# A change to a kernel

A Trainium2 kernel in Tile for eight cores. Each change is traced through the code before it is run; then its result is given, and at the end why.

## The inputs

From the reference program:

~~~python
kernel_name = 'mk_adaln_attn_ffn_d1_seqx_r4_7d7228'
~~~

The reference program's inputs, by name, type and shape, before any split over the cores:

~~~text
x: bfloat16 [4, 512, 256]
cond_512: bfloat16 [4, 128]
L0_cond_down_project: bfloat16 [256, 64]
L0_cond_down_gamma: bfloat16 [128, 64]
L0_cond_down_beta: bfloat16 [128, 64]
L0_cond_up_project: bfloat16 [64, 256]
L0_cond_up_gamma: bfloat16 [128, 256]
L0_cond_up_beta: bfloat16 [128, 256]
L0_attn_Wp: bfloat16 [256, 40]
L0_attn_bp: bfloat16 [40]
L0_attn_Wv: bfloat16 [256, 256]
L0_attn_Wo: bfloat16 [256, 256]
L0_cond2_W_dec: bfloat16 [128, 7710]
L0_cond2_b_dec: bfloat16 [7710]
L0_cond2_V: bfloat16 [30, 256]
L0_ffn_gate_w: bfloat16 [8, 256]
L0_ffn_expert_w: bfloat16 [8, 256, 256]
~~~

## The kernel

This version passes the check below.

~~~python
import numpy as np
import ml_dtypes
import concourse.bass as bass
import concourse.tile as tile
from concourse import mybir
from concourse.replica_groups import get_cc_xor_peer_info
BF = mybir.dt.bfloat16
F32 = mybir.dt.float32
U32 = mybir.dt.uint32
ACT = mybir.ActivationFunctionType
ALU = mybir.AluOpType
AX = mybir.AxisListType
NEG = -30000.0
ARMS = 128
def input_shard_spec():
    return {
        "x": (("core_a", "core_b"), None, None),
        "L0_ffn_expert_w": (("core_a", "core_b", "hbm"), None, None),
    }
def _features():
    a = np.zeros((128, 4, 128), np.float32)
    for g in range(4):
        for hh in range(2):
            h = 2 * g + hh
            f = 0
            for depth in range(1, 6):
                for node in range(1 << depth):
                    for j in range(depth):
                        bit = (node >> (depth - 1 - j)) & 1
                        row = h * 5 + j + (0 if bit else 40)
                        a[row, g, hh * 64 + f] = 1.0
                    f += 1
    return a.reshape(128, 512)
def _masks():
    i = np.arange(128)[:, None]
    j = np.arange(128)[None, :]
    out = np.zeros((128, 2, 2, 128), np.float32)
    for h in range(2):
        out[:, h, 0, :] = np.where(j <= i, 0.0, NEG)
        out[:, h, 1, :] = np.where((j <= i) if h else (j < i), 0.0, NEG)
    return out.reshape(128, 512)
def kernel(tc, ins, outs):
    nc = tc.nc
    bf = ml_dtypes.bfloat16
    x, cond = ins["x"], ins["cond_512"]
    out = outs[0]
    iota = np.arange(8, dtype=np.float32)[None, :].repeat(128, 0)
    spread_cols = np.zeros((128, 128), np.float32)
    for n in range(72):
        spread_cols[n if n < 32 else n - 16 if n < 64 else n - 32, n] = 1.0
    cst_np = np.concatenate([_features(), _masks(), iota, spread_cols], axis=1)
    idn_d = nc.inline_tensor(np.eye(128, dtype=np.float32).astype(bf), name="idn_d")
    cst_d = nc.inline_tensor(cst_np.astype(bf), name="cst_d")
    with (
        tc.sbuf_pool(name="w", bufs=1) as W,
        tc.sbuf_pool(name="pt", bufs=8) as PTP,
        tc.sbuf_pool(name="sm", bufs=4) as SM,
        tc.sbuf_pool(name="mx", bufs=16) as MX,
        tc.psum_pool(name="pa", bufs=3) as PA,
        tc.psum_pool(name="pb", bufs=2) as PB,
        tc.psum_pool(name="px", bufs=1) as PX,
        tc.psum_pool(name="pc", bufs=2) as PC,
    ):
        def pa(shape, dt=F32):
            return PA.tile(shape, dt, name="pa_t", tag="pa_t")
        def px(shape, dt=F32):
            return PX.tile(shape, dt, name="px_t", tag="px_t")
        def pb(shape, dt=F32):
            return PB.tile(shape, dt, name="pb_t", tag="pb_t")
        def pc(shape, dt=F32):
            return PC.tile(shape, dt, name="ctx", tag="ctx")
        with tc.manual_schedule():
            nc.scalar.preload_act_table_set("natural_log_exp_and_others")
            x_sb = W.tile([128, 2, 2, 256], BF, name="x_sb")
            xv = x[0].rearrange("(hf p par) d -> p hf par d", hf=2, par=2)
            ident_t = W.tile([128, 128], BF, name="ident_t")
            ident = ident_t[:]
            cT = W.tile([128, 4], BF, name="cT")
            gd = W.tile([128, 2, 64], BF, name="gd")
            dp = W.tile([128, 2, 64], BF, name="dp")
            wc = W.tile([128, 2, 336], BF, name="wc")
            gu = W.tile([128, 2, 256], BF, name="gu")
            up = W.tile([128, 256], BF, name="up")
            bpt = W.tile([80, 1], BF, name="bpt")
            feat = W.tile([80, 512], BF, name="feat")
            cst = W.tile([128, 648], BF, name="cst")
            wd = W.tile([128, 1088], BF, name="wd")
            we = W.tile([128, 2, 256], BF, name="we")
            vg = W.tile([128, 256], BF, name="vg")
            bd = W.tile([128, 188], BF, name="bd")
            wo = W.tile([128, 2, 256], BF, name="wo")
            V = nc.vector
            S = nc.scalar
            P = nc.gpsimd
            SP = nc.sync
            T = nc.tensor
            junk = W.tile([128, 512], BF, name="junk")
            def flat(k):
                return ins[k].rearrange("(t p) h -> p t h", p=128)
            V.memset(junk[:], 0.0)
            V.memset(vg[:], 0.0)
            V.memset(wd[:, 990:1088], 0.0)
            SP.dma_start(out=dp[:], in_=flat("L0_cond_down_project"))
            S.dma_start(out=cT[:], in_=cond.rearrange("b c -> c b"))
            SP.dma_start(out=x_sb[:, 0], in_=xv[:, 0])
            S.dma_start(out=ident, in_=idn_d[:, :])
            SP.dma_start(out=gu[:, 1, :], in_=ins["L0_cond_up_beta"][:, :])
            S.dma_start(out=up[0:64, :], in_=ins["L0_cond_up_project"][:, :])
            SP.dma_start(out=wc[:, :, 0:40], in_=flat("L0_attn_Wp"))
            SP.dma_start(out=x_sb[:, 1], in_=xv[:, 1])
            P.dma_start(out=gd[:, 0, :], in_=ins["L0_cond_down_gamma"][:, :])
            P.dma_start(out=gd[:, 1, :], in_=ins["L0_cond_down_beta"][:, :])
            P.dma_start(out=gu[:, 0, :], in_=ins["L0_cond_up_gamma"][:, :])
            bpv = ins["L0_attn_bp"].rearrange("(p o) -> p o", o=1)
            P.dma_start(out=bpt[0:40, :], in_=bpv)
            P.dma_start(out=bpt[40:80, :], in_=bpv)
            P.dma_start(out=vg[0:30, :], in_=ins["L0_cond2_V"][:, :])
            P.dma_start(out=vg[32:40, :], in_=ins["L0_ffn_gate_w"][:, :])
            P.dma_start(out=wd[:, 960:990], in_=ins["L0_cond2_W_dec"][:, 7680:7710])
            SP.dma_start(out=wc[:, :, 80:336], in_=flat("L0_attn_Wv"))
            SP.dma_start(out=feat[:], in_=cst_d[0:80, 0:512])
            SP.dma_start(out=we[:], in_=ins["L0_ffn_expert_w"][0].rearrange("(t p) h -> p t h", p=128))
            pid_a = S.partition_id()
            wdv = ins["L0_cond2_W_dec"][:, 0:7680].rearrange("m (j i k) -> m j i k", j=2, k=30)
            S.dma_start(out=wd[:, 0:960].rearrange("m (j i k) -> m j i k", j=2, k=30), in_=wdv[:, :, bass.ds(pid_a * 16, 16), :])
            SP.dma_start(out=cst[:], in_=cst_d[:, 512:1160])
            pid_s = SP.partition_id()
            bdv = ins["L0_cond2_b_dec"][0:7680].rearrange("(j i k) -> i j k", j=2, k=30)
            V.memset(bd[:], 0.0)
            SP.dma_start(out=bd[0:16, 0:60].rearrange("i (j k) -> i j k", j=2), in_=bdv[bass.ds(pid_s * 16, 16), :, :])
            P.dma_start(out=bd[0:1, 60:90], in_=ins["L0_cond2_b_dec"][7680:7710].rearrange("(o k) -> o k", o=1))
            SP.dma_start(out=wo[:], in_=flat("L0_attn_Wo"))
            iot = cst[:, 512:520]
            idp = cst[:, 520:648]
            pid_v = V.partition_id()
            bsel = V.snap(pid_v // 2)
            hsel = V.snap(pid_v % 2)
            wdb = W.tile([128, 2, 128], BF, name="wdb")
            V.memset(wdb[:, :, 64:128], 0.0)
            V.memset(up[64:128, :], 0.0)
            ones = W.tile([128, 128], BF, name="ones")
            V.memset(ones[:], 1.0)
            mk = W.tile([128, 512], BF, name="mk")
            V.memset(mk[:, 0:256], 0.0)
            sgn = W.tile([80, 1], F32, name="sgn")
            V.memset(sgn[:], -1.0)
            V.memset(sgn[0:40], 1.0)
            uul = W.tile([128, 40], BF, name="uul")
            V.memset(uul[:], 0.0)
            vgT = W.tile([128, 2, 128], BF, name="vgT")
            V.memset(vgT[:, :, 72:128], 0.0)
            isx = W.tile([128, 40], BF, name="isx")
            V.memset(isx[:], 0.0)
            va = W.tile([128, 4, 8, 33], BF, name="va")
            V.memset(va[:, :, :, 32:33], 1.0)
            uT = W.tile([128, 4, 160], BF, name="uT")
            V.memset(uT[:], 0.0)
            qz = W.tile([128, 2, 4, 2, 128], BF, name="qz")
            V.memset(qz[:, 1], 0.0)
            P.memset(qz[:, 0], 0.0)
            pid_g = P.partition_id()
            wrm = pc([128, 512])
            def warm(n, cols=512):
                for _ in range(n):
                    T.matmul(wrm[:, 0:cols], lhsT=junk[:, 0:128], rhs=junk[:, 0:cols], start=True, stop=True)
            xT = W.tile([128, 2, 4, 128], BF, name="xT")
            def transpose_x(hf, copies=(V.tensor_copy, S.copy)):
                for dt, pp in ((0, pa), (1, pb)):
                    p = pp([128, 2, 128], BF)
                    for t in range(2):
                        T.transpose(p[:, t], x_sb[:, hf, t, dt * 128 : dt * 128 + 128], ident)
                    copies[dt](xT[:, dt, 2 * hf : 2 * hf + 2], p[:])
            def xTs(dt, hf):
                return xT[:, dt, 2 * hf : 2 * hf + 2].rearrange("p t q -> p (t q)")
            act = W.tile([128, 4, 128], BF, name="act")
            actf = act[:].rearrange("p t q -> p (t q)")
            zv = W.tile([80, 2, 256], F32, name="zv")
            ze = W.tile([80, 2, 256], F32, name="ze")
            lp = W.tile([80, 2, 256], BF, name="lp")
            def down(hf):
                p = pa([128, 256])
                for dt in range(2):
                    T.matmul(p[:], lhsT=wdb[:, dt], rhs=xTs(dt, hf), start=dt == 0, stop=dt == 1)
                return p
            def path_x(hf):
                zp = pa([128, 256])
                for dt in range(2):
                    T.matmul(zp[0:80], lhsT=wc[:, dt, 0:80], rhs=xTs(dt, hf), start=dt == 0, stop=False)
                return zp
            def path_act(hf, zp):
                T.matmul(zp[0:80], lhsT=ww[:, 0:80], rhs=actf[:, hf * 256 : hf * 256 + 256], start=False, stop=True)
                V.tensor_scalar(zv[:, hf], zp[0:80], bias[:], -40.0, ALU.add, ALU.max)
            def exp_path(hf):
                S.activation(ze[:, hf], zv[:, hf], ACT.Exp, scale=-1.0)
            def log_path(hf):
                S.activation(lp[:, hf], ze[:, hf], ACT.Ln, bias=1.0)
            c_col = W.tile([128, 1], BF, name="c_col")
            wdn = W.tile([128, 2, 64], F32, name="wdn")
            ug = W.tile([128, 2], F32, name="ug")
            ub = W.tile([128, 2], BF, name="ub")
            upT = W.tile([128, 2, 128], BF, name="upT")
            wg = W.tile([128, 2, 336], BF, name="wg")
            bias = W.tile([80, 1], F32, name="bias")
            def up_weights(n0, n1):
                p = pb([128, n1 - n0])
                for dt in range(2):
                    T.matmul(p[:], lhsT=ub[:, dt : dt + 1].broadcast_to([128, 128]), rhs=wc[:, dt, n0:n1], start=dt == 0, stop=False)
                for dt in range(2):
                    T.matmul(p[:], lhsT=upT[:, dt], rhs=wg[:, dt, n0:n1], start=False, stop=dt == 1)
                V.tensor_copy(ww[:, n0:n1], p[:])
            ww = W.tile([128, 336], BF, name="ww")
            def values_x(hf, p, tt):
                for dt in range(2):
                    T.matmul(p[:, tt], lhsT=xT[:, dt, 2 * hf + tt], rhs=wc[:, dt, 80:336], start=tt + dt == 0, stop=False, skip_group_check=True)
            def values_act(hf, p, tt):
                T.matmul(p[:, tt], lhsT=act[:, 2 * hf + tt], rhs=ww[:, 80:336], start=False, stop=True, skip_group_check=True)
            def values_out(hf, p, copy):
                copy(va[:, 2 * hf : 2 * hf + 2, :, 0:32], p[:].rearrange("p t (h e) -> p t h e", h=8))
            fs = [W.tile([128, 4, 2, 128], BF, name=f"f{hf}") for hf in range(2)]
            def features(hf, gp, copies=True, pool=pa):
                p = pool([128, 2, 256])
                for gg in range(2):
                    g = 2 * gp + gg
                    T.matmul(p[:, gg], lhsT=feat[:, g * 128 : g * 128 + 128], rhs=lp[:, hf], start=True, stop=True)
                S.activation(fs[hf][:, 2 * gp : 2 * gp + 2].rearrange("p g t q -> p g (t q)"), p[:], ACT.Exp, scale=-1.0)
                if copies:
                    queries(hf, gp, P.tensor_copy, hsel_g)
            def queries(hf, gp, copy, sel):
                for hh in range(2):
                    r = hh * 64
                    copy(
                        qz[r : r + 62, hf, 2 * gp : 2 * gp + 2, hh], fs[hf][r : r + 62, 2 * gp : 2 * gp + 2, bass.ds(sel, 1), :].rearrange("p g o q -> p (g o) q")
                    )
            hsel_g = P.snap(pid_g % 2)
            weT = W.tile([128, 2, 2, 128], BF, name="weT")
            bb = W.tile([16, 2, 416], BF, name="bb")
            def gate_basis():
                p = px([128, 2, 72])
                for ht in range(2):
                    T.matmul(p[:, ht], lhsT=vg[:, ht * 128 : ht * 128 + 128], rhs=idp[:, 0:72], start=ht == 0, stop=True, skip_group_check=True)
                V.tensor_copy(vgT[:, :, 0:72], p[:])
            def gate_project():
                p = px([128, 8])
                for ht in range(2):
                    T.matmul(p[:], lhsT=vgT[:, ht], rhs=vgT[:, ht, 64:72], start=ht == 0, stop=ht == 1)
                S.copy(isx[0:30, 32:40], p[0:30])
            def expert_transpose():
                p = px([128, 2, 2, 128], BF)
                for ht in range(2):
                    for ft in range(2):
                        T.transpose(p[:, ht, ft], we[:, ft, ht * 128 : ht * 128 + 128], ident)
                V.tensor_copy(weT[:], p[:])
            def decode_u(p, i0, i1):
                for i in range(i0, min(i1, 32)):
                    T.matmul(p[:, i, :], lhsT=wd[:, 30 * i : 30 * i + 128], rhs=cT[:], start=i == 0, stop=False, skip_group_check=True)
                if i1 > 32:
                    T.matmul(p[:, 32, 0:1], lhsT=wd[:, 960:1088], rhs=c_col[:], start=False, stop=False, skip_group_check=True)
            def decode_bias(p):
                for jj in range(2):
                    T.matmul(
                        p[:, 16 * jj : 16 * jj + 16, :], lhsT=bd[:, 30 * jj : 30 * jj + 128], rhs=ident[:, 0:16].unsqueeze(2).broadcast_to([128, 16, 4]),
                        start=False, stop=False, skip_group_check=True,
                    )
                T.matmul(p[:, 32, :], lhsT=bd[:, 60:188], rhs=ident[:, 0:1].broadcast_to([128, 4]), start=False, stop=True, skip_group_check=True)
                V.tensor_copy(uT[:, :, 0:33], p[:].rearrange("k i b -> k b i"))
            def finish_u():
                p = px([128, 9, 40])
                for j in range(2):
                    for b in range(4):
                        T.matmul(p[:, 4 * j + b], lhsT=uT[:, b, 16 * j : 16 * j + 128], rhs=isx[:], start=j + b == 0, stop=True, skip_group_check=True)
                T.matmul(p[:, 8], lhsT=uT[:, 0, 32:160], rhs=isx[:], start=False, stop=True, skip_group_check=True)
                S.copy(bb[:, :, 0:160].rearrange("p j (b k) -> p j b k", b=4), p[0:16, 0:8].rearrange("p (j b) k -> p j b k", j=2))
                S.copy(uul[0:1, :], p[0:1, 8])
            def finish_g():
                p = pc([128, 256])
                for ht in range(2):
                    T.matmul(p[:], lhsT=vgT[:, ht], rhs=weT[:, ht].rearrange("p a b -> p (a b)"), start=ht == 0, stop=False)
                T.matmul(p[:], lhsT=idp, rhs=vg[:], start=False, stop=True)
                for j in range(2):
                    S.copy(bb[:, j, 160:416], p[32 * j : 32 * j + 16])
            warm(5)
            V.tensor_copy(c_col[:], cT[:, bass.ds(bsel, 1)])
            warm(2, 128)
            pg0 = pb([128, 64])
            T.matmul(pg0[:], lhsT=c_col[:].broadcast_to([128, 128]), rhs=gd[:, 0], start=True, stop=True)
            warm(1, 256)
            pg1 = px([128, 64])
            T.matmul(pg1[:], lhsT=c_col[:].broadcast_to([128, 128]), rhs=gd[:, 1], start=True, stop=True)
            V.tensor_tensor(wdn[:], dp[:], pg0[:].unsqueeze(1).broadcast_to([128, 2, 64]), ALU.mult)
            V.tensor_tensor(wdb[:, :, 0:64], wdn[:], pg1[:].unsqueeze(1).broadcast_to([128, 2, 64]), ALU.add)
            transpose_x(0)
            pq = px([128, 2, 2])
            for k in range(2):
                for dt in range(2):
                    T.matmul(pq[:, k, dt : dt + 1], lhsT=gu[:, k, dt * 128 : dt * 128 + 128], rhs=c_col[:], start=True, stop=True)
            V.tensor_copy(ug[:], pq[:, 0])
            V.tensor_copy(ub[:], pq[:, 1])
            V.tensor_scalar(wc[:, :, 40:80], wc[:, :, 0:40], -1.0, None, ALU.mult)
            for dt in range(2):
                V.tensor_scalar(wg[:, dt, 0:80], wc[:, dt, 0:80], ug[:, dt : dt + 1], None, ALU.mult)
            warm(1, 256)
            pu = pb([128, 2, 128], BF)
            for dt in range(2):
                T.transpose(pu[:, dt, :], up[:, dt * 128 : dt * 128 + 128], ident)
            S.copy(upT[:], pu[:])
            d0 = down(0)
            S.activation(actf[:, 0:256], d0[:], ACT.Relu)
            z0 = path_x(0)
            up_weights(0, 80)
            transpose_x(1, (S.copy, V.tensor_copy))
            V.tensor_tensor(bias[:], bpt[:], sgn[:], ALU.mult)
            for dt in range(2):
                P.tensor_scalar(wg[:, dt, 80:336], wc[:, dt, 80:336], ug[:, dt : dt + 1], 0.0, ALU.mult, ALU.add)
            xo = W.tile([128, 2, 256], BF, name="xo")
            P.tensor_copy(xo[:].unsqueeze(2), x_sb[:, :, bass.ds(hsel_g, 1), :])
            xTo = W.tile([128, 2, 2, 128], BF, name="xTo")
            for hf in range(2):
                P.tensor_copy(xTo[:, :, hf], xT[:, :, 2 * hf : 2 * hf + 2][:, :, bass.ds(hsel_g, 1)].rearrange("p d o q -> p (d o) q"))
            path_act(0, z0)
            d1 = down(1)
            S.activation(actf[:, 256:512], d1[:], ACT.Relu)
            z1 = path_x(1)
            v0 = pc([128, 2, 256])
            values_x(0, v0, 0)
            exp_path(0)
            log_path(0)
            path_act(1, z1)
            exp_path(1)
            up_weights(80, 336)
            expert_transpose()
            V.tensor_copy(mk[:, 256:512].unsqueeze(1), cst[:, 0:512].rearrange("p (h k) -> p h k", h=2)[:, bass.ds(hsel, 1)])
            V.tensor_copy(isx[0:30, 0:32], ident[0:30, 0:32])
            features(0, 0, False)
            log_path(1)
            features(0, 1, False)
            values_x(0, v0, 1)
            for tt in range(2):
                values_act(0, v0, tt)
            values_out(0, v0, S.copy)
            hsel_a = S.snap(pid_a % 2)
            bbr = W.tile([128, 2, 416], BF, name="bbr")
            recvs = [W.tile([128, 4, 2, 256], BF, name=f"recv{qt}") for qt in range(2)]
            with tc.collective(replica_groups=[list(range(8))], shared_outs=[bbr[:], recvs[0][:], recvs[1][:]], sems=3) as cc:
                st = {}
                ctxs = {}
                def ctx_tile(qt, half):
                    if (qt, half) not in ctxs:
                        ctxs[qt, half] = PC.tile([128, 8 if qt == 0 else 4, 33], F32, name="ctx", tag="ctx")
                        if qt == 0:
                            ctxs[0, 1] = ctxs[0, 0]
                    return ctxs[qt, half]
                def score(qt, g, by, heads=(0, 1)):
                    if qt == 0:
                        p = pa([128, 2, 256])
                        for hh in range(2):
                            T.matmul(p[:, hh], lhsT=qz[:, 0, g, hh], rhs=fs[0][:, g].rearrange("p t q -> p (t q)"), start=True, stop=True)
                        ss = {0: p[:, 0], 1: p[:, 1]}
                    else:
                        ss = {}
                        for hh in heads:
                            p = pa([128, 512])
                            for hf in range(2):
                                T.matmul(p[:, hf * 256 : hf * 256 + 256], lhsT=qz[:, 1, g, hh], rhs=fs[hf][:, g].rearrange("p t q -> p (t q)"), start=True, stop=True)
                            ss[hh] = p[:]
                    m0 = 256 if qt == 0 else 0
                    for hh in heads:
                        mx = MX.tile([128, 1], F32, name="mx")
                        jk = PTP.tile([128, 512], BF, name="jk")
                        V.tensor_tensor_reduce(out=jk[:, m0:512], in0=ss[hh], in1=mk[:, m0:512], scale=-0.2, scalar=1e30, op0=ALU.add, op1=ALU.min, accum_out=mx[:])
                        st["jk", qt, g, hh] = jk, mx
                    for hh in heads:
                        if by[hh] is not None:
                            shift(qt, g, hh, by[hh])
                def shift(qt, g, hh, by):
                    jk, mx = st["jk", qt, g, hh]
                    m0 = 256 if qt == 0 else 0
                    jm = st[qt, g, hh] = PTP.tile([128, 512], BF, name="jm")
                    by.tensor_scalar(jm[:, m0:512], jk[:, m0:512], -1.0, mx[:], ALU.mult, ALU.add)
                def probs(qt, g, hh=None):
                    tp = pb([128, 4, 128])
                    pt = PTP.tile([128, 4, 128], BF, name="pt")
                    hs = range(2) if hh is None else (hh,)
                    n = 4 // len(hs)
                    for i, h in enumerate(hs):
                        jm = st[qt, g, h]
                        for t in range(n):
                            k = 128 * (4 - n + t)
                            T.matmul(tp[:, i * n + t], lhsT=jm[:, k : k + 128], rhs=ident, start=i + t == 0, stop=True, skip_group_check=True)
                    S.activation(pt[:], tp[:], ACT.Exp)
                    for i, h in enumerate(hs):
                        st["pt", qt, g, h] = pt[:, i * n : i * n + n]
                def context(qt, g, hs=(0, 1)):
                    ctx = ctx_tile(qt, g // 2)
                    first = g == 0 or (qt == 1 and g == 2)
                    n = 2 + 2 * qt
                    for hh in hs:
                        pt = st.pop(("pt", qt, g, hh))
                        h = 2 * g + hh - (4 * (g // 2) if qt else 0)
                        for t in range(n):
                            T.matmul(
                                ctx[:, h], lhsT=pt[:, t], rhs=va[:, t, 2 * g + hh], start=first and hh + t == 0, stop=t == n - 1, skip_group_check=True
                            )
                VC, SC = V.tensor_copy, S.copy
                uu = W.tile([128, 2, 40], BF, name="uu")
                wou = W.tile([128, 2, 40], BF, name="wou")
                woT = W.tile([128, 2, 2, 128], BF, name="woT")
                def wo_transpose():
                    p = pc([128, 2, 2, 128], BF)
                    for dt in range(2):
                        for ct in range(2):
                            T.transpose(p[:, dt, ct], wo[:, ct, dt * 128 : dt * 128 + 128], ident)
                    S.copy(woT[:], p[:])
                def gather_u(pp):
                    p = pp([128, 2, 40])
                    for ct in range(2):
                        for dt in range(2):
                            T.matmul(p[:, ct], lhsT=woT[:, dt, ct], rhs=uu[:, dt], start=dt == 0, stop=dt == 1)
                    S.copy(wou[:], p[:])
                def normalize(qt, ct, steps="rm"):
                    ctx = ctx_tile(qt, ct)
                    n = 8 if qt == 0 else 4
                    if "r" in steps:
                        rec = st["rec", qt, ct] = SM.tile([128, n], F32, name="rec")
                        V.reciprocal(rec[:], ctx[:, :, 32])
                    if "m" in steps:
                        ctn = SM.tile([128, n, 32], BF, name="ctn")
                        V.tensor_tensor(ctn[:], ctx[:, :, 0:32], st["rec", qt, ct][:].unsqueeze(2).broadcast_to([128, n, 32]), ALU.mult)
                        for i in range(n // 4):
                            st["ctn", qt, ct + i] = ctn[:, 4 * i : 4 * i + 4]
                def turn(qt, cts, pp, copy):
                    p = pp([128, len(cts), 128], BF)
                    cxT = SM.tile([128, len(cts), 128], BF, name="cxT")
                    for i, ct in enumerate(cts):
                        T.transpose(p[:, i], st["ctn", qt, ct].rearrange("p h e -> p (h e)"), ident)
                        st["cxT", qt, ct] = cxT[:, i]
                    copy(cxT[:], p[:])
                def scores_x(qt, pp):
                    c0 = 32 * qt
                    zs = st["zs", qt] = pp([128, 40 - c0])
                    T.matmul(zs[:], lhsT=ones[:], rhs=uul[:, c0:40], start=True, stop=False)
                    for dt in range(2):
                        T.matmul(zs[:], lhsT=xTo[:, dt, qt], rhs=uu[:, dt, c0:40], start=False, stop=False)
                def scores_ctx(qt, ct):
                    T.matmul(st["zs", qt][:], lhsT=st["cxT", qt, ct], rhs=wou[:, ct, 32 * qt : 40], start=False, stop=ct == 1)
                reps = W.tile([128, 5, 2, 8, 16], BF, name="reps")
                def spread(i, a):
                    for j in range(2):
                        P.tensor_copy(reps[:, i, j], a[:, 16 * j : 16 * j + 16].unsqueeze(1).broadcast_to([128, 8, 16]))
                def rep(i, j):
                    return reps[:, i, j].rearrange("p e k -> p (e k)")
                def basis_x(qt, pp):
                    zr = st["zr", qt] = pp([128, 2, 128])
                    for j in range(2):
                        T.matmul(zr[:, j], lhsT=rep(4, j), rhs=ones[:], start=j == 0, stop=False, skip_group_check=True)
                        for dt in range(2):
                            T.matmul(zr[:, j], lhsT=rep(dt, j), rhs=xTo[:, dt, qt], start=False, stop=False, skip_group_check=True)
                def basis_ctx(qt, ct):
                    zr = st["zr", qt]
                    for j in range(2):
                        T.matmul(zr[:, j], lhsT=rep(2 + ct, j), rhs=st["cxT", qt, ct], start=False, stop=ct == 1, skip_group_check=True)
                    if ct == 1:
                        zrs = st["zrs", qt] = SM.tile([128, 2, 128], BF, name="zrs")
                        S.copy(zrs[:], zr[:])
                def out_x(qt, po):
                    st["po", qt] = po
                    for i, p in enumerate(po):
                        n = 256 // len(po)
                        T.matmul(p[:], lhsT=ident, rhs=xo[:, qt, i * n : i * n + n], start=True, stop=False)
                def out_ctx(qt, ct):
                    for i, p in enumerate(st["po", qt]):
                        n = 256 // len(st["po", qt])
                        T.matmul(p[:], lhsT=st["cxT", qt, ct], rhs=wo[:, ct, i * n : i * n + n], start=False, stop=False)
                def choose(qt, steps="tie"):
                    zs = st["zs", qt]
                    gate = zs[:, 32 - 32 * qt : 40 - 32 * qt]
                    if "t" in steps:
                        top = st["top", qt] = SM.tile([128, 8], F32, name="top")
                        V.max(top[:], gate)
                    if "i" in steps:
                        idx = st["idx", qt] = SM.tile([128, 8], U32, name="idx")
                        V.max_index(idx[:], st["top", qt][:], gate)
                    if "z" in steps:
                        zz = st["zz", qt] = SM.tile([128, 2, 8, 16], BF, name="zz")
                        V.tensor_tensor(
                            zz[:], st["eq"][:].unsqueeze(1).unsqueeze(3).broadcast_to([128, 2, 8, 16]),
                            zs[:, 0:32].rearrange("p (j k) -> p j k", j=2).unsqueeze(2).broadcast_to([128, 2, 8, 16]), ALU.mult,
                        )
                    if "e" in steps:
                        idx = st["idx", qt]
                        if qt == 0:
                            eq = st["eq"] = SM.tile([128, 8], BF, name="eq")
                            V.tensor_tensor(eq[:], iot, idx[:, 0:1].broadcast_to([128, 8]), ALU.is_equal)
                        else:
                            eq = st["zz", qt] = SM.tile([128, 8, 16], BF, name="eqw")
                            V.tensor_tensor(eq[:], iot.unsqueeze(2).broadcast_to([128, 8, 16]), idx[:, 0:1].unsqueeze(2).broadcast_to([128, 8, 16]), ALU.is_equal)
                def turn_zz(qt, pp):
                    n = 2 - qt
                    p = pp([128, n, 128], BF)
                    for j in range(n):
                        src = st["zz", qt][:, j] if qt == 0 else st["zz", qt][:]
                        T.transpose(p[:, j], src.rearrange("p e k -> p (e k)"), ident)
                    zzT = st["zzT", qt] = SM.tile([128, 2, 128], BF, name="zzT")
                    if qt == 0:
                        V.tensor_copy(zzT[:], p[:])
                    else:
                        V.tensor_tensor(zzT[:], st["zrs", qt][:], p[:].broadcast_to([128, 2, 128]), ALU.mult)
                def expert(qt):
                    zzT, po = st["zzT", qt], st["po", qt]
                    n = 256 // len(po)
                    for i, p in enumerate(po):
                        for j in range(2):
                            T.matmul(p[:], lhsT=zzT[:, j], rhs=bbr[:, j, 160 + i * n : 160 + i * n + n], start=False, stop=j == 1)
                        ((SC,) if qt == 0 else (VC, SC))[i](recvs[qt][:, 0, 0, i * n : i * n + n], p[:])
                ov = out.rearrange("b (q p par) d -> p b q par d", q=2, par=2)
                def send(qt):
                    recv = recvs[qt]
                    for arm in tc.SwitchCoreId([mybir.EngineType.Pool, mybir.EngineType.SP], n=ARMS):
                        r = arm.logical % 8
                        if r:
                            to = get_cc_xor_peer_info(arm.logical, r, node_id_4=arm.node_id_4)
                            mask, n, m = to.peer_dma_mask, 0, 0
                            for e in range(16):
                                if mask >> e & 1 and n < 8:
                                    m |= 1 << e
                                    n += 1
                            cc.remote_dma(
                                recv[:, r // 2, r % 2, :], recv[:, 0, 0, :], remote_sem=cc.sems[1 + qt],
                                pid=to.peer_pid, routing_id=to.peer_routing_id, dma_engine_mask=m,
                            )
                        else:
                            cc.wait_inc(cc.sems[1 + qt], 7 * 8, acquire=[recv[:]])
                            nc.sync.dma_start(out=ov[:, :, qt], in_=recv[:])
                VC, SC = V.tensor_copy, S.copy
                VV, PP, NN = (V, V), (P, P), (None, None)
                queries(0, 0, VC, hsel)
                gate_basis()
                pd = pc([128, 33, 4])
                decode_u(pd, 0, 9)
                score(0, 0, NN)
                features(1, 0, False, pb)
                gate_project()
                queries(0, 1, P.tensor_copy, hsel_g)
                shift(0, 0, 0, V)
                shift(0, 0, 1, V)
                score(0, 1, NN)
                features(1, 1, False, pb)
                queries(1, 0, P.tensor_copy, hsel_g)
                decode_u(pd, 9, 33)
                decode_bias(pd)
                queries(1, 1, SC, hsel_a)
                shift(0, 1, 0, P)
                shift(0, 1, 1, V)
                score(0, 2, PP)
                probs(0, 0)
                finish_u()
                score(0, 3, PP)
                score(1, 0, PP, (0,))
                probs(0, 1)
                score(1, 0, PP, (1,))
                finish_g()
                inc = cc.remote_dma_broadcast_einops(
                    bbr[:].rearrange("p j f -> p (j f)"), bb[:].rearrange("p j f -> p (j f)"), remote_sem=cc.sems[0], repeat="R p f -> S (R p) f"
                )
                probs(0, 2)
                score(1, 1, PP, (0,))
                wo_transpose()
                probs(0, 3)
                score(1, 1, PP, (1,))
                context(0, 0)
                score(1, 2, PP, (0,))
                probs(1, 0, 0)
                context(0, 1)
                cc.wait_inc(cc.sems[0], inc, acquire=[bbr[:]])
                V.tensor_copy(uu[:], bbr[:, :, bass.ds(bsel * 40, 40)])
                score(1, 2, PP, (1,))
                probs(1, 0, 1)
                context(0, 2)
                score(1, 3, NN, (0,))
                probs(1, 1, 0)
                gather_u(px)
                score(1, 3, NN, (1,))
                probs(1, 1, 1)
                context(0, 3)
                shift(1, 3, 0, V)
                normalize(0, 0, "r")
                shift(1, 3, 1, V)
                normalize(0, 0, "m")
                v1 = px([128, 2, 256])
                probs(1, 2, 0)
                values_x(1, v1, 0)
                values_act(1, v1, 0)
                probs(1, 2, 1)
                values_x(1, v1, 1)
                values_act(1, v1, 1)
                values_out(1, v1, VC)
                spread(4, uul)
                for dt in range(2):
                    spread(dt, uu[:, dt])
                for dt in range(2):
                    spread(2 + dt, wou[:, dt])
                probs(1, 3, 0)
                probs(1, 3, 1)
                turn(0, (0, 1), pa, VC)
                scores_x(0, px)
                context(1, 0)
                context(1, 1)
                scores_ctx(0, 0)
                scores_ctx(0, 1)
                normalize(1, 0, "r")
                choose(0, "t")
                normalize(1, 0, "m")
                choose(0, "i")
                context(1, 2)
                context(1, 3, (0,))
                context(1, 3, (1,))
                choose(0, "e")
                normalize(1, 1, "r")
                choose(0, "z")
                normalize(1, 1, "m")
                out_x(0, [pb([128, 256])])
                turn(1, (0,), pa, SC)
                basis_x(1, pa)
                turn_zz(0, px)
                turn(1, (1,), pb, SC)
                out_ctx(0, 0)
                out_ctx(0, 1)
                scores_x(1, pa)
                scores_ctx(1, 0)
                basis_ctx(1, 0)
                scores_ctx(1, 1)
                expert(0)
                send(0)
                choose(1)
                basis_ctx(1, 1)
                po1 = [pa([128, 128]), pc([128, 128])]
                out_x(1, po1)
                out_ctx(1, 0)
                turn_zz(1, px)
                out_ctx(1, 1)
                expert(1)
                send(1)
~~~

## The check

Each version is built for the chip and then run in the instruction-level simulator with its race detector on. The run must end, and the outputs must be finite and agree with the reference within bounds. A version can fail by a data race, a semaphore race, a deadlock, NaN or inf, wrong values, a read of memory that it has not written, or a refusal by the build. The simulator fills memory that was never written with NaN and refuses most reads of bytes that still belong to an earlier tile. Tile gives a tile its slot at its first write; tiles of one tag take their slots in the order in which the code first writes them, while other ready work may be reordered; a deadlock over slots is found when the kernel is built. The race detector takes semaphore waits and drains, with what follows from them, as order. Queue order serves between TensorE's matmuls and transposes, except in the row-tile case below; on another engine it does not order a compute instruction's write after an earlier compute instruction's read, whatever the distance. It also counts as data races, when nothing orders them, two engines on one PSUM bank and 32-partition quadrant, reads included; two matmuls from different row tiles of one tiling mode into one bank and quadrant; and two Pool instructions in which different Q7 cores both read or both write the same 16 partitions, the cores being counted from each operand's start partition. A wait on an engine's compute instruction covers its earlier compute instructions. Most reads of SBUF or PSUM bytes last written under another tensor's name are refused, padding included.

## Change 1, to the kernel above

~~~diff
--- before.py
+++ after.py
@@ -104,13 +104,13 @@
             S.dma_start(out=cT[:], in_=cond.rearrange("b c -> c b"))
             SP.dma_start(out=x_sb[:, 0], in_=xv[:, 0])
             S.dma_start(out=ident, in_=idn_d[:, :])
-            SP.dma_start(out=gu[:, 1, :], in_=ins["L0_cond_up_beta"][:, :])
             S.dma_start(out=up[0:64, :], in_=ins["L0_cond_up_project"][:, :])
             SP.dma_start(out=wc[:, :, 0:40], in_=flat("L0_attn_Wp"))
             SP.dma_start(out=x_sb[:, 1], in_=xv[:, 1])
             P.dma_start(out=gd[:, 0, :], in_=ins["L0_cond_down_gamma"][:, :])
             P.dma_start(out=gd[:, 1, :], in_=ins["L0_cond_down_beta"][:, :])
             P.dma_start(out=gu[:, 0, :], in_=ins["L0_cond_up_gamma"][:, :])
+            P.dma_start(out=gu[:, 1, :], in_=ins["L0_cond_up_beta"][:, :])
             bpv = ins["L0_attn_bp"].rearrange("(p o) -> p o", o=1)
             P.dma_start(out=bpt[0:40, :], in_=bpv)
             P.dma_start(out=bpt[40:80, :], in_=bpv)
@@ -119,11 +119,11 @@
             P.dma_start(out=wd[:, 960:990], in_=ins["L0_cond2_W_dec"][:, 7680:7710])
             SP.dma_start(out=wc[:, :, 80:336], in_=flat("L0_attn_Wv"))
             SP.dma_start(out=feat[:], in_=cst_d[0:80, 0:512])
+            SP.dma_start(out=cst[:], in_=cst_d[:, 512:1160])
             SP.dma_start(out=we[:], in_=ins["L0_ffn_expert_w"][0].rearrange("(t p) h -> p t h", p=128))
             pid_a = S.partition_id()
             wdv = ins["L0_cond2_W_dec"][:, 0:7680].rearrange("m (j i k) -> m j i k", j=2, k=30)
             S.dma_start(out=wd[:, 0:960].rearrange("m (j i k) -> m j i k", j=2, k=30), in_=wdv[:, :, bass.ds(pid_a * 16, 16), :])
-            SP.dma_start(out=cst[:], in_=cst_d[:, 512:1160])
             pid_s = SP.partition_id()
             bdv = ins["L0_cond2_b_dec"][0:7680].rearrange("(j i k) -> i j k", j=2, k=30)
             V.memset(bd[:], 0.0)
@@ -190,7 +190,6 @@
             def path_act(hf, zp):
                 T.matmul(zp[0:80], lhsT=ww[:, 0:80], rhs=actf[:, hf * 256 : hf * 256 + 256], start=False, stop=True)
                 V.tensor_scalar(zv[:, hf], zp[0:80], bias[:], -40.0, ALU.add, ALU.max)
-            def exp_path(hf):
                 S.activation(ze[:, hf], zv[:, hf], ACT.Exp, scale=-1.0)
             def log_path(hf):
                 S.activation(lp[:, hf], ze[:, hf], ACT.Ln, bias=1.0)
@@ -225,12 +224,15 @@
                 S.activation(fs[hf][:, 2 * gp : 2 * gp + 2].rearrange("p g t q -> p g (t q)"), p[:], ACT.Exp, scale=-1.0)
                 if copies:
                     queries(hf, gp, P.tensor_copy, hsel_g)
-            def queries(hf, gp, copy, sel):
+            def features1(hf, g, pool):
+                p = pool([128, 256])
+                T.matmul(p[:], lhsT=feat[:, g * 128 : g * 128 + 128], rhs=lp[:, hf], start=True, stop=True)
+                S.activation(fs[hf][:, g].rearrange("p t q -> p (t q)"), p[:], ACT.Exp, scale=-1.0)
+            def queries(hf, gp, copy, sel, gs=(0, 2)):
                 for hh in range(2):
                     r = hh * 64
-                    copy(
-                        qz[r : r + 62, hf, 2 * gp : 2 * gp + 2, hh], fs[hf][r : r + 62, 2 * gp : 2 * gp + 2, bass.ds(sel, 1), :].rearrange("p g o q -> p (g o) q")
-                    )
+                    a, b = 2 * gp + gs[0], 2 * gp + gs[1]
+                    copy(qz[r : r + 62, hf, a:b, hh], fs[hf][r : r + 62, a:b, bass.ds(sel, 1), :].rearrange("p g o q -> p (g o) q"))
             hsel_g = P.snap(pid_g % 2)
             weT = W.tile([128, 2, 2, 128], BF, name="weT")
             bb = W.tile([16, 2, 416], BF, name="bb")
@@ -290,25 +292,26 @@
             V.tensor_tensor(wdb[:, :, 0:64], wdn[:], pg1[:].unsqueeze(1).broadcast_to([128, 2, 64]), ALU.add)
             transpose_x(0)
             pq = px([128, 2, 2])
-            for k in range(2):
-                for dt in range(2):
-                    T.matmul(pq[:, k, dt : dt + 1], lhsT=gu[:, k, dt * 128 : dt * 128 + 128], rhs=c_col[:], start=True, stop=True)
+            for dt in range(2):
+                T.matmul(pq[:, 0, dt : dt + 1], lhsT=gu[:, 0, dt * 128 : dt * 128 + 128], rhs=c_col[:], start=True, stop=True)
             V.tensor_copy(ug[:], pq[:, 0])
-            V.tensor_copy(ub[:], pq[:, 1])
             V.tensor_scalar(wc[:, :, 40:80], wc[:, :, 0:40], -1.0, None, ALU.mult)
             for dt in range(2):
                 V.tensor_scalar(wg[:, dt, 0:80], wc[:, dt, 0:80], ug[:, dt : dt + 1], None, ALU.mult)
-            warm(1, 256)
+            d0 = down(0)
+            S.activation(actf[:, 0:256], d0[:], ACT.Relu)
             pu = pb([128, 2, 128], BF)
             for dt in range(2):
                 T.transpose(pu[:, dt, :], up[:, dt * 128 : dt * 128 + 128], ident)
-            S.copy(upT[:], pu[:])
-            d0 = down(0)
-            S.activation(actf[:, 0:256], d0[:], ACT.Relu)
+            V.tensor_copy(upT[:], pu[:])
+            for dt in range(2):
+                T.matmul(pq[:, 1, dt : dt + 1], lhsT=gu[:, 1, dt * 128 : dt * 128 + 128], rhs=c_col[:], start=True, stop=True)
+            V.tensor_copy(ub[:], pq[:, 1])
             z0 = path_x(0)
             up_weights(0, 80)
+            V.tensor_tensor(bias[:], bpt[:], sgn[:], ALU.mult)
+            path_act(0, z0)
             transpose_x(1, (S.copy, V.tensor_copy))
-            V.tensor_tensor(bias[:], bpt[:], sgn[:], ALU.mult)
             for dt in range(2):
                 P.tensor_scalar(wg[:, dt, 80:336], wc[:, dt, 80:336], ug[:, dt : dt + 1], 0.0, ALU.mult, ALU.add)
             xo = W.tile([128, 2, 256], BF, name="xo")
@@ -316,23 +319,21 @@
             xTo = W.tile([128, 2, 2, 128], BF, name="xTo")
             for hf in range(2):
                 P.tensor_copy(xTo[:, :, hf], xT[:, :, 2 * hf : 2 * hf + 2][:, :, bass.ds(hsel_g, 1)].rearrange("p d o q -> p (d o) q"))
-            path_act(0, z0)
+            log_path(0)
             d1 = down(1)
             S.activation(actf[:, 256:512], d1[:], ACT.Relu)
             z1 = path_x(1)
             v0 = pc([128, 2, 256])
             values_x(0, v0, 0)
-            exp_path(0)
-            log_path(0)
             path_act(1, z1)
-            exp_path(1)
             up_weights(80, 336)
-            expert_transpose()
+            features1(0, 0, pa)
+            features1(0, 1, pb)
             V.tensor_copy(mk[:, 256:512].unsqueeze(1), cst[:, 0:512].rearrange("p (h k) -> p h k", h=2)[:, bass.ds(hsel, 1)])
             V.tensor_copy(isx[0:30, 0:32], ident[0:30, 0:32])
-            features(0, 0, False)
             log_path(1)
             features(0, 1, False)
+            expert_transpose()
             values_x(0, v0, 1)
             for tt in range(2):
                 values_act(0, v0, tt)
@@ -350,7 +351,13 @@
                             ctxs[0, 1] = ctxs[0, 0]
                     return ctxs[qt, half]
                 def score(qt, g, by, heads=(0, 1)):
-                    if qt == 0:
+                    if qt == 0 and g == 0:
+                        ss = {}
+                        for hh, pool in enumerate((pa, pb)):
+                            p = pool([128, 256])
+                            T.matmul(p[:], lhsT=qz[:, 0, 0, hh], rhs=fs[0][:, 0].rearrange("p t q -> p (t q)"), start=True, stop=True)
+                            ss[hh] = p[:]
+                    elif qt == 0:
                         p = pa([128, 2, 256])
                         for hh in range(2):
                             T.matmul(p[:, hh], lhsT=qz[:, 0, g, hh], rhs=fs[0][:, g].rearrange("p t q -> p (t q)"), start=True, stop=True)
@@ -532,7 +539,8 @@
                             nc.sync.dma_start(out=ov[:, :, qt], in_=recv[:])
                 VC, SC = V.tensor_copy, S.copy
                 VV, PP, NN = (V, V), (P, P), (None, None)
-                queries(0, 0, VC, hsel)
+                queries(0, 0, VC, hsel, (0, 1))
+                queries(0, 0, P.tensor_copy, hsel_g, (1, 2))
                 gate_basis()
                 pd = pc([128, 33, 4])
                 decode_u(pd, 0, 9)
~~~

### Trace

1. The hunks, in order.
   - DMAs: `gu[:, 1, :]` moves from the SP queue to the P queue, and `cst` goes ahead of `we` on SP.
   - `path_act`: takes over the Exp that `exp_path` held.
   - Helpers: new `features1`, one head pair per [128, 256] PSUM tile. `queries` gets `gs`.
   - Prologue: `pq` is filled in two parts around `d0` and `pu`; one `warm` goes; the `upT` copy moves from S to V; `bias` and `path_act(0, z0)` move ahead of `transpose_x(1)`.
   - Middle: `log_path(0)` goes before `d1`; `features1(0, 0, pa)` and `features1(0, 1, pb)` replace `features(0, 0)`; `expert_transpose` moves later.
   - `score(0, 0)`: two tiles, tags `pa_t` and `pb_t`.
   - `queries(0, 0)`: V copies group 0, P copies group 1.

2. DMAs. Is each moved read still after its writer? `gu[:, 1]` is read by `lhsT=gu[:, 1, ...]`, issued after the P `dma_start`. `cst` is read by the `mk` copy, `idp` and `iot`, all later. `we` is read by `expert_transpose`. Every DMA has its own destination bytes, and Tile makes the semaphores. No queue is relied on for order, as the Trainium skill's DMA page requires. Closed.

3. Names. Both calls `exp_path(0)` and `exp_path(1)` are gone along with the `def`, so no dangling name remains. The Exp now reads `zv[:, hf]` one line after V writes it. `log_path(0)` follows `path_act(0)`, and `log_path(1)` follows `path_act(1)`, so `ze` is written before each Ln.

4. Two-part `pq`, one bank. Could T write `pq[:, 1, ...]` while V reads `pq[:, 0]` for `ug`? They share a bank and all quadrants, which would be a collision. The accesses belong to one tile, and Tile serialises different engines on one bank of a tensor, so the second pair waits for the `ug` copy. `start=True` there clears only bits: the Trainium skill's PSUM page says the data stays, and no group is open in the bank. No other `px` tile is first written between `pq` and its last reader `ub`, so the single `px` slot is not asked for twice. Closed.

5. Does that wait make a cycle?
   - T: `pq` k=0, `d0`, `pu`, `pq` k=1, `z0`, `up_weights(0, 80)`, path matmul, `transpose_x(1)`.
   - V: `ug`, `wc[40:80]`, two `wg`, `upT`, `ub`, `ww`, `bias`, the `zv` op, the dt=1 copy of `transpose_x(1)`.
   - S: Relu of `d0`, Exp of half 0, the dt=0 copy, Ln, Relu of `d1`.
   
   `upT` needs `pu`, ahead of k=1 on T. `ub` needs k=1, which needs only `ug`. `ww` needs `ub`, `upT` and `wg`, all earlier. The path matmul needs `ww` and the Relu; the Exp needs `zv`. Each edge points forward.

6. `bias` before `path_act(0)`: `V.tensor_tensor(bias[:], bpt[:], sgn[:], ALU.mult)` is now directly in front of it, so the read is of written bytes. Both inputs start at partition 0. Same-engine read after write is an access Tile tracks.

7. `pa` slots, three. First writes: x transpose 0, `d0`, `z0`, x transpose 1, `d1`, `z1`, `features1(0, 0)`, `features(0, 1)`, then score (0,0) head 0, score (0,1). Transpose 1 takes transpose 0's slot after V's copy; `d1` takes `d0`'s after the Relu; `z1` takes `z0`'s after the `zv` op, now earlier. `features1(0, 0)` follows transpose 1's S copy, `features(0, 1)` the Relu of `d1`, score head 0 the `zv` op of half 1. Score (0,1) needs the Exp of `features1(0, 0)`. All releases are earlier in their queues.

8. `pb` slots, two. First writes: `pg0`, x transpose 0, `pu`, `up_weights(0, 80)`, x transpose 1, `up_weights(80, 336)`, `features1(0, 1)`, score (0,0) head 1, `features(1, 0)`, `features(1, 1)`. Score head 1 needs V's `ww[80:336]` copy. `features(1, 0)` needs the Exp of `features1(0, 1)`. `features(1, 1)` needs V's reduce of score (0,0) head 1. V reaches that reduce after `queries(0, 0)` and the `gate_basis` copy, whose matmuls precede the score on T. No deadlock.

9. Shapes. `fs[0][:, 0]` is [128, 2, 128], flattened to [128, 256], equal to `p`. `queries(0, 0, ..., (0, 1))` gives a=0, b=1: destination [62, 1, 128], source [62, 1, 1, 128] merged to [62, 1, 128]. With `(1, 2)`: group 1. With the default, `gp=1` gives 2:4. In `score`, `ss[hh]` is [128, 256], matching `jk[:, 256:512]` and `mk[:, 256:512]`. Scores need `qz[:, 0, 0, hh]`: V's 62 rows over the memset zeros, the same numbers as one combined tile gave.

10. The new Pool copies into `qz[r:r+62, 0, 1:2, hh]`. At r=64, cores counted from the start partition make core 0 write 64–79, while `P.memset(qz[:, 0], 0.0)` wrote those with core 4. Is the pair ordered? `up_weights(80, 336)` on T reads `wg[:, dt, 80:336]`, which Pool wrote after the memset. `features1(0, 1)` follows it on T, its Exp on S waits for that matmul, and the Pool copy waits for the Exp. A wait on Pool's `wg` covers the earlier memset. So a chain of waits runs from memset to copy. Closed by those lines.

11. Pool neighbours. `queries(0, 1, P.tensor_copy, hsel_g)` writes groups 2:4, other bytes, with the same starts 0 and 64, hence the same cores. `xo` and `xTo` before it touch neither `fs` nor `qz`. V writes group 0, Pool group 1; both only read `fs[0]`, in separate groups. Operands are all SBUF, so Pool meets no PSUM.

12. Reordered tail. `expert_transpose` uses `px` after `pq` and before `gate_basis`, as its order requires. `v0` stays an open accumulation in its own `pc` bank; the transpose goes to the `px` bank, so its bit clearing does not touch `v0`. `values_act` still follows `ww[80:336]`. The V copy of `pu` to `upT` is a bf16 PSUM read into SBUF, legal on VectorE. The removed `warm` fed nothing.

13. Weighing. No fault followed from any step. The riskiest new access is the Pool copy of group 1 against the Pool memset of `qz[:, 0]`, closed by the `wg` read in `up_weights(80, 336)` ahead of `features1`. Next is the second fill of `pq`, closed by Tile's bank tracking. The forecast is a pass.

Verdict before the run: it passes the check (chance of passing: 88 in 100).

### Result

The version passed the check.

## Why change 1 passed

A near version produced NaN or inf:

~~~text
concourse.bass_interp.WorkerFailure: Worker process crashed during simulation: 1 (exit code 1), 2 (exit code 1), 3 (exit code 1), 4 (exit code 1), 5 (exit code 1), 6 (exit code 1), 7 (exit code 1), 8 (exit code 1)
Worker 1 raised bass_rust.NonfiniteError: dt.float32@pa_t_256_set:[[256, 80], [1, 256]]_acted has 10086 nonfinite elements, 49.248046875%
(The other workers' errors are in this exception's `raised`, and on stderr.)
~~~

From that version to this one:

~~~diff
--- before.py
+++ after.py
@@ -13,5 +13,4 @@
 NEG = -30000.0
 ARMS = 128
-EXP40 = float(np.exp(40.0))
 def input_shard_spec():
     return {
@@ -145,6 +144,6 @@
             V.memset(mk[:, 0:256], 0.0)
             sgn = W.tile([80, 1], F32, name="sgn")
-            V.memset(sgn[:], 1.0)
-            V.memset(sgn[0:40], -1.0)
+            V.memset(sgn[:], -1.0)
+            V.memset(sgn[0:40], 1.0)
             uul = W.tile([128, 40], BF, name="uul")
             V.memset(uul[:], 0.0)
@@ -191,6 +190,6 @@
             def path_act(hf, zp):
                 T.matmul(zp[0:80], lhsT=ww[:, 0:80], rhs=actf[:, hf * 256 : hf * 256 + 256], start=False, stop=True)
-                S.activation(zv[:, hf], zp[0:80], ACT.Exp, bias=bias[:], scale=-1.0)
-                V.tensor_scalar(ze[:, hf], zv[:, hf], EXP40, None, ALU.min)
+                V.tensor_scalar(zv[:, hf], zp[0:80], bias[:], -40.0, ALU.add, ALU.max)
+                S.activation(ze[:, hf], zv[:, hf], ACT.Exp, scale=-1.0)
             def log_path(hf):
                 S.activation(lp[:, hf], ze[:, hf], ACT.Ln, bias=1.0)
~~~

The place where the near version broke is the Exp that change 1 puts inside `path_act`. In fp32 it overflows once its argument passes about 88.7. Here the argument is bounded first: `V.tensor_scalar(zv[:, hf], zp[0:80], bias[:], -40.0, ALU.add, ALU.max)` forces `zv` to at least -40, so `ACT.Exp, scale=-1.0` gives at most e^40, about 2.4e17. `Ln` with `bias=1.0` then gives at most about 40.

The near version ran Exp straight on `zp[0:80]` and clamped afterwards with `EXP40, None, ALU.min`. The message names an activation result, `_acted`, on a `pa_t` view of 80 rows by 256: 10086 of 20480 elements, 49.248%. That matches this Exp; the half `hf` is not named. Rows 40 to 79 carry the negated logits of rows 0 to 39 (`wc[:, :, 40:80]` is -1.0 times `wc[:, :, 0:40]`), so at most one of each of the 40 × 256 = 10240 pairs should overflow; 10086 is 98.5% of those, likely infinities. A later minimum could bound the stored value, but the run stops at the non-finite result itself.

The deciding rule comes from the message: a non-finite activation result ends the run. The clamp-first order is in the code.

On a chip. No chip run of this version is shown, and a pass in the simulator leaves that open.

The trace in hindsight. Steps 5, 7 and 8 support the pass, since the queue orders and slot turns recount correctly, and step 10 orders the Pool copy after the memset through the `wg` read. Step 3 checks that `zv` is written before the Exp but never asks how large its argument can be; the -40 clamp goes unexamined. Step 11 closes `xo` and `xTo` by different bytes, although they follow `wg` on Pool and lie outside step 10's chain. The pass settles that the detector reports nothing there; it does not show which order or rule is responsible.

To carry over. When an Exp is moved or fused next to a clamp, check that the clamp bounds its input: a minimum taken on the result comes after the simulator has already refused the infinity.
